# A change to a kernel

A Trainium2 kernel in raw Bass. Each change is traced through the code before it is run; then its result is given, and at the end why.

## The inputs

From the reference program:

~~~python
kernel_name = 'mk_conv_preact_d4_conv_nchw384_r2_eb9fee'
~~~

The reference program's inputs, by name, type and shape:

~~~text
x: float32 [2, 192, 64, 64]
L0_conv_w_qkv: float32 [576, 192]
L0_conv_w_dw3: float32 [576, 1, 3, 3]
L0_conv_w_dw5: float32 [576, 1, 5, 5]
L0_conv_w_dw7: float32 [576, 1, 7, 7]
L0_conv_w_pconv: float32 [576, 1728]
L0_conv_w_proj: float32 [192, 192]
L0_conv_temperature: float32 [8, 1, 1]
L0_conv_attn_scales: float32 [3]
L1_conv_w_qkv: float32 [576, 192]
L2_conv_W_proj: float32 [416, 192]
L2_conv_b_proj: float32 [416]
L2_conv_A_log: float32 [192, 16]
L2_conv_D: float32 [192]
L2_conv_dt_bias: float32 [192]
L2_conv_W_out: float32 [192, 192]
L2_conv_b_out: float32 [192]
L3_conv_w: float32 [192, 1, 7, 7]
L3_conv_b: float32 [192]
~~~

## The kernel

This version passes the check below. Parts that the changes do not touch are left out, as marked.

~~~python
import concourse.bass as bass
from concourse import mybir
from contextlib import ExitStack
F32 = mybir.dt.float32
BF16 = mybir.dt.bfloat16
F16 = mybir.dt.float16
ALU = mybir.AluOpType
ACT = mybir.ActivationFunctionType
AX = mybir.AxisListType.X
B, C, H, W = 2, 192, 64, 64
HW = H * W
HC = C // 2
QKV = 3 * C
# ... lines 14 to 17 left out
NT = 3
KS = [3, 5, 7]
PHASES = 32
BLOCKS = 128
TAPROWS = 56
YS = 3
MD = 3 * PHASES
# ... lines 25 to 27 left out
TAPS0 = 2 * MD
SHIFTED = [0, 1, 2, 5, 6, 7]
BP = 8
UPB = BP // 2
NBATCH = QKV // (2 * BP)
NK = 14
# ... lines 34 to 38 left out
class Arena:
    def __init__(self, mem, size):
        self.mem, self.size, self.at = mem, size, 0
    def take(self, *dims):
        n = 1
        for d in dims:
            n *= d
        v = self.mem[:, self.at:self.at + n]
        self.at += n
        assert self.at <= self.size, (self.at, self.size)
        if len(dims) == 2:
            v = v.rearrange("p (a b) -> p a b", a=dims[0])
        if len(dims) == 3:
            v = v.rearrange("p (a b c) -> p a b c", a=dims[0], b=dims[1])
        return v
    def take16(self, *dims, dt=BF16):
        n = 1
        for d in dims:
            n *= d
        v = self.mem[:, self.at:self.at + n // 2].bitcast(dt)
        self.at += n // 2
        assert self.at <= self.size
        if len(dims) == 2:
            v = v.rearrange("p (a b) -> p a b", a=dims[0])
        if len(dims) == 3:
            v = v.rearrange("p (a b c) -> p a b c", a=dims[0], b=dims[1])
        return v
def pieces(t):
    if t < 2:
        return [(0, t, 0, 128)]
    return [(0, 0, 128, 64), (64, 1, 128, 64)]
# ... lines 70 to 83 left out
def build(nc, inp, out):
    with ExitStack() as ctx:
        SIZE = 53100
        mem = ctx.enter_context(nc.sbuf_tensor("mem", [128, SIZE], F32))
        ps = ctx.enter_context(nc.psum_tensor("ps", [128, 8, 512], F32))
        n_sem = [0]
        def sem(name):
            n_sem[0] += 1
            return ctx.enter_context(nc.semaphore(f"{name}_{n_sem[0]}"))
        sem.norm_steps = [0]
        sem.product = [sem(n) for n in ("product_weights_high_part", "product_weights_low_part", "product_x_high_part",
                                        "product_x_low_part", "product_in_psum", "product_added")]
        sem.product_uses = [0, 0]
        sem.attention = [sem(n) for n in ("attn_consts", "attn_chain", "attn_square_sums", "attn_roots", "attn_k_diagonal",
                                          "attn_k_broadcast", "attn_centred", "attn_exp")]
        sem.attention_steps = [0]
        sem.norm = ([sem("norm_x_loaded") for _ in range(NT)], sem("norm_consts"), sem("norm_moments"),
                    sem("norm_vector_chain"), sem("norm_averaged"), sem("norm_rooted"), sem("norm_var_ready"),
                    [sem("norm_tile_done") for _ in range(NT)])
        def dram(name, shape):
            return nc.dram_tensor(name, shape, F32).ap()
        base_d = nc.dram_tensor("base_phases", [TAPROWS, QKV, PITCH0], F16).ap()
        d_dram = nc.dram_tensor("depthwise_out", [PHASES, 3 * QKV, 4 * BLOCKS], F16).ap()
# ... lines 107 to 109 left out
        xin = inp["x"].rearrange("b c h w -> b c (h w)")
        xout = out.rearrange("b c h w -> b c (h w)")
        ar = Arena(mem, SIZE)
        ident = ar.take(128)
# ... lines 114 to 121 left out
        layer0_depthwise(nc, sem, fresh(), ps, inp, xin, ident, base_d, d_dram, gacc)
        vpx = mem[:, SIZE - NT * HW:SIZE].bitcast(F16).rearrange("p (a f t c) -> p a f t c", a=2, f=PHASES, t=NT)
        early = Arena(mem, SIZE - NT * HW)
        early.at = early.size - 1400
        vt = mem[:, early.at - NT * HW:early.at].bitcast(F16).rearrange("p (a t n) -> p a t n", a=2, t=NT)
        early = (early.take(HH), early.take(2), early.take(3), early.take(HD, HD), early.take(HD), early.take(2, C),
                 early.take16(128, dt=F16))
        layer0_pointwise(nc, sem, fresh(), ps, inp, d_dram, gacc, vpx, early, ident)
        ar = fresh()
        xt = ar.take(NT, HW)
        keep = ar.at
        layer0_attention(nc, sem, fresh(), ps, inp, vpx, vt, early, ident, gacc, attn_w, xin, xt, stats)
# ... lines 134 to 140 stand in the diff
    mv = ar.take(NT, 2)
    sq = ar.take(NT, 1)
# ... lines 143 to 146 left out
    rs = ar.take(NT)
    t1 = ar.take(NT)
    nb = ar.take(NT)
    (loaded, consts, stat_done, chain, averaged, rooted, ready, normed) = sem.norm
    before = sem.norm_steps[0]
    steps = (NT * 8 if ready_stats is None else 0) + NT + 1 + 4 + 7
    sem.norm_steps[0] = before + steps
# ... lines 154 to 169 stand in the diff
            if more_sp is not None:
                more_sp(sp)
        if more_pool is not None:
            @block.gpsimd
            def _(pool):
                more_pool(pool)
        @block.vector
        def _(dve):
            n = [before]
            def step(ins):
                ins.then_inc(chain, 1)
# ... lines 181 to 189 stand in the diff
            if n[0]:
                dve.wait_ge(chain, n[0])
# ... lines 192 to 196 left out
            step(nc.vector.tensor_tensor(sq[:, :, 0], mv[:, :, 0], mv[:, :, 0], ALU.mult))
            nc.vector.tensor_tensor(mv[:, :, 1], mv[:, :, 1], sq[:, :, 0], ALU.add).then_inc(stat_done, 1)
            dve.wait_ge(averaged, L + 1)
            step(nc.vector.tensor_copy(gst, ps[:, 0:NT, 0:2]))
            step(nc.vector.tensor_tensor(msq, gst[:, :, 0], gst[:, :, 0], ALU.mult))
            step(nc.vector.tensor_tensor(var, gst[:, :, 1], msq, ALU.subtract))
            step(nc.vector.tensor_scalar(var, var, EPS_GN, None, ALU.add))
            nc.vector.tensor_copy(t1, var).then_inc(ready, 1)
            dve.wait_ge(rooted, L + 1)
            step(nc.vector.reciprocal(rs, sd))
            step(nc.vector.tensor_tensor(sd, rs, rs, ALU.mult))
            step(nc.vector.tensor_tensor(sd, sd, var, ALU.mult))
            step(nc.vector.tensor_scalar(sd, sd, -0.5, 1.5, ALU.mult, ALU.add))
# ... lines 210 to 221 stand in the diff
        def _(pe):
            pe.wait_ge(consts, 16 * (L + 2))
            pe.wait_ge(stat_done, L + 1)
            for t in range(NT):
                last = linear(nc, ps[:, t, 0:2], gm[:, 0:192], gm[:, 192:384], 0, t, mv, 0, 2)
# ... lines 227 to 249 stand in the diff
    ext = ar.take16(len(SHIFTED), 4, PITCH0, dt=F16)
    win = ar.take16(NWIN, BP, PITCH0, dt=F16)
# ... lines 252 to 262 stand in the diff
    taps_cleared = sem("l0_taps_cleared")
# ... lines 264 to 269 stand in the diff
    base_stored = [sem("l0_base_stored") for _ in range(NSTB)]
    w_loaded = [sem("l0_taps_loaded") for _ in range(NTB)]
# ... lines 272 to 276 left out
    dw_lo = sem("l0_depthwise_low_part")
    d_stored = [sem("l0_depthwise_stored") for _ in range(NSTG)]
# ... lines 279 to 296 left out
    def dense_taps(n):
        return (w32[n % NTB].rearrange("p (c s) -> p c s", s=TAPS0)[0:64 + TAPROWS, :, 0:MD],
                [wh[n % 2][0:64 + TAPROWS, a * WB:a * WB + WB].rearrange("p (c s) -> p c s", s=YS * MD)[:, :, 2 * MD:3 * MD] for a in range(2)])
    def edge_taps(n, q):
        size, pitch = 8 * (q + 1), MD + PHASES - 8 * (q + 1)
        at = MD + 16 * (0, 1, 3)[q]
        src = w32[n % NTB].rearrange("p (c s) -> p c s", s=TAPS0)[0:64 + TAPROWS, :, at:at + 2 * size]
        dst = [wh[n % 2][0:64 + TAPROWS, a * WB + PHASES * q:a * WB + PHASES * q + WB].rearrange("p (c s) -> p c s", s=YS * MD)
               [:, :, 0:2 * pitch].rearrange("p c (o s) -> p c o s", o=2)[:, :, :, 0:size] for a in range(2)]
        return src.rearrange("p c (o s) -> p c o s", o=2), dst
    NTAP = 4
    def dw_banks(u):
        return 2 + 2 * (u % 3)
    def stg_part(n, k, a):
# ... lines 311 to 323 stand in the diff
                sp.dma_start(base_d[4 * g:4 * g + 4, 128 * m:128 * m + width(m)].rearrange("r c n -> c r n"),
                             stb[0:width(m), j % NSTB]).then_inc(base_stored[j % NSTB], 16)
            def store_shifted(m, g):
                if g in SHIFTED:
                    row = 32 + 4 * (g - 5) if g >= 5 else 44 + 4 * g
                    sp.wait_ge(ext_done, shifts_to(m, g))
                    sp.dma_start(base_d[row:row + 4, 128 * m:128 * m + width(m)].rearrange("r c n -> c r n"),
                                 ext[0:width(m), SHIFTED.index(g)]).then_inc(ext_stored[SHIFTED.index(g)], 16)
            def wait_stored(m):
                for slot in range(NSTB):
                    sp.wait_ge(base_stored[slot], 32 * (m + 1))
                for slot in range(len(SHIFTED)):
                    sp.wait_ge(ext_stored[slot], 16 * (m + 1))
            def load_windows(n):
                slot, c0 = n % NWIN, 2 * BP * n
                for t in range(2):
                    sp.dma_start(win[64 * t:64 * t + TAPROWS, slot], base_d[:, c0 + BP * t:c0 + BP * t + BP]).then_inc(win_loaded[slot], 16)
            def store_out(n):
                sp.wait_ge(dw_lo, UPB * (n + 1))
# ... lines 343 to 352 stand in the diff
                    store_shifted(0, g - 1)
            store_shifted(0, 7)
# ... lines 355 to 357 left out
            for n in range(NBATCH):
                if n >= 1:
                    store_out(n - 1)
                if n + 2 < NBATCH:
                    if n >= 1:
                        sp.wait_ge(dw_sum, UPB * n)
                    if (n + 2) % BP == 0:
                        wait_stored((n + 2) // BP)
                    load_windows(n + 2)
# ... lines 367 to 373 stand in the diff
                for h in range(2):
                    if n == PW_AT + 3 * h:
                        sp.wait_ge(base_sum, 2 * 8 * NM)
# ... lines 377 to 385 stand in the diff
                if m:
# ... lines 387 to 392 stand in the diff
                for b in range(B):
                    p = slice(64 * b, 64 * b + 64)
                    nc.tensor.matmul(base_psum(m, g, b), w[p, 1, c0:c0 + width(m)], xn[p, 2, x], start=False, stop=True).then_inc(base_sum, 1)
            def unit(n, k):
                u = UPB * n + k
                if u >= 3:
                    pe.wait_ge(dw_lo, u - 2)
                for pair in (2 * k, 2 * k + 1):
                    for o in (1, 0, 2):
                        lo, hi = 8 * (o == 0), BLOCKS - 8 * (o == 2)
                        for i, (a, xa) in enumerate(((0, 0), (1, 0), (0, 1))):
                            for t in range(2):
# ... lines 405 to 408 left out
                                c0 = a * WB + YS * MD * pair + MD * (0, 2, 1)[o]
# ... lines 410 to 412 left out
            pe.wait_ge(base_loaded, 16)
# ... lines 414 to 425 left out
        def _(act):
# ... lines 427 to 434 left out
            def taps(n):
                act.wait_ge(w_loaded[n % NTB], 32 * (n // NTB + 1))
                if n >= 2:
                    act.wait_ge(dw_sum, UPB * (n - 1))
                else:
                    act.wait_ge(taps_cleared, NTB + 2 * (n + 1))
                src, dst = dense_taps(n)
                nc.scalar.copy(dst[0], src).then_inc(w_hi, 1)
                for q in range(3):
                    src, dst = edge_taps(n, q)
                    nc.scalar.copy(dst[0], src).then_inc(w_hi, 1)
            def unit(n, k):
                u = UPB * n + k
                act.wait_ge(dw_sum, u + 1)
# ... lines 449 to 456 stand in the diff
                    for m, g in base_before(n, k):
                        base(m, g)
                    unit(n, k)
                    if k == 1 and n + 1 < NBATCH:
                        taps(n + 1)
                if n in (PW_AT + 1, PW_AT + 4):
                    h = (n - PW_AT) // 3
                    act.wait_ge(pw_in, 16 * (h + 1))
                    nc.scalar.copy(pw[:, 0, NK // 2 * h:NK // 2 * (h + 1)], pw32).then_inc(pw_hi, 1)
        @block.gpsimd
        def _(pool):
            def shift(m, g):
                if g in SHIFTED:
                    pool.wait_ge(base_lo, 2 * (8 * m + g) + 2)
                    if m:
                        pool.wait_ge(ext_stored[SHIFTED.index(g)], 16 * m)
                    src, dst = grid(stb[0:width(m), (8 * m + g) % NSTB]), grid(ext[0:width(m), SHIFTED.index(g)])
                    if g >= 5:
                        src, dst = src[:, :, :, 0:7], dst[:, :, :, 1:8]
                    else:
                        src, dst = src[:, :, :, 1:8], dst[:, :, :, 0:7]
                    nc.gpsimd.tensor_copy(dst, src).then_inc(ext_done, 1)
            def split_taps(n):
                pool.wait_ge(w_hi, NTAP * (n + 1))
                src, dst = dense_taps(n)
                nc.gpsimd.tensor_tensor(dst[1], src, dst[0], ALU.subtract).then_inc(w_lo, 1)
# ... lines 483 to 489 stand in the diff
                shift(0, g)
            for n in range(NBATCH):
                if n + 1 < NBATCH:
# ... lines 493 to 496 left out
        def _(dve):
# ... lines 498 to 502 left out
            def unit(n, k):
# ... lines 504 to 515 stand in the diff
                    for m, g in base_before(n, k):
                        base(m, g)
                    unit(n, k)
                if n in (PW_AT + 2, PW_AT + 5):
                    h = (n - PW_AT) // 3
                    dve.wait_ge(pw_hi, h + 1)
                    half = slice(NK // 2 * h, NK // 2 * (h + 1))
                    nc.vector.tensor_tensor(pw[:, 1, half], pw32, pw[:, 0, half], ALU.subtract).then_inc(pw_lo, 1)
def layer0_pointwise(nc, sem, ar, ps, inp, d_dram, gacc, vpx, early, ident):
    NSLOT = 3
    pw = ar.take16(2, NK, QKV, dt=F16)
    dbuf = ar.take16(NSLOT, NK * 1024, dt=F16)
    dbuf = dbuf.rearrange("p s (k n) -> p s k n", k=NK)
    qkv = ar.take(2, 2 * C)
    sq = ar.take(2, 2 * C)
    sqsum = ar.take(B, 2 * C)
    ones = ar.take(1)
# ... lines 533 to 538 stand in the diff
    qkv_out = sem("l0_qk_in_sbuf_and_v_high_part")
    gram_sum = sem("l0_gram_in_psum")
    sem.loads = [(d_loaded[k % NSLOT][k // NSLOT], 48 * ((NJ - 1 - k % NSLOT) // NSLOT + 1)) for k in range(2 * NSLOT)]
# ... lines 542 to 547 left out
    sem.wproj = sem("l0_wproj_loaded")
# ... lines 549 to 551 left out
    with nc.Block() as block:
        @block.sync
        def _(sp):
            for j in range(NJ):
                if j >= NSLOT:
# ... lines 557 to 563 stand in the diff
                    sp.dma_start(bm[0:HC], inp["head_mask"]).then_inc(attn_consts, 16)
                    sp.dma_start(temp[0:HC], inp["temperature_rows"]).then_inc(attn_consts, 16)
# ... lines 566 to 570 left out
        def _(pe):
            def pconv(i):
                j, f, b = i // 4, i // 2 % 2, i % 2
                if i >= 2:
# ... lines 575 to 580 stand in the diff
                            d = dbuf[rows, j % NSLOT, k, 512 * f + 256 * a + 128 * b:512 * f + 256 * a + 128 * b + 128]
                            ins = nc.tensor.matmul(ps[:, 2 * (i % 2) + h, 0:HALF], d, pw[rows, wa, k, HALF * h:HALF * h + HALF],
                                                   start=(k == 0 and n == 0), stop=(k == NK - 1 and n == 2))
                ins.then_inc(acc_done, 1)
            def gram(i):
# ... lines 586 to 588 left out
                for h in range(2):
                    ins = nc.tensor.matmul(ps[0:HC, 4 + b, HC * h:HC * h + HC], x[:, h * HC:(h + 1) * HC], x[:, C + h * HC:C + (h + 1) * HC],
                                           start=(f == 0 and h == 0), stop=(f == PHASES - 1), skip_group_check=True)
                ins.then_inc(gram_sum, 1)
# ... lines 593 to 599 stand in the diff
            gram(NBLK - 1)
            pe.wait_ge(sq_added, NBLK)
            for b in range(B):
                for x in range(2):
                    for h in range(2):
                        c0 = C * x + HC * h
                        ins = nc.tensor.matmul(ps[0:HC, 6, 4 * x + 2 * b + h:4 * x + 2 * b + h + 1], sqsum[:, b, c0:c0 + HC], ones,
# ... lines 607 to 609 left out
        def _(dve):
# ... lines 611 to 613 left out
            for i in range(NBLK):
# ... lines 615 to 621 left out
                nc.vector.tensor_tensor(sq[:, i % 2], qkv[:, i % 2], qkv[:, i % 2], ALU.mult).then_inc(squared, 1)
                dve.wait_ge(squared, i + 1)
                nc.vector.tensor_tensor(sqsum[:, i % 2], sqsum[:, i % 2], sq[:, i % 2], ALU.add).then_inc(sq_added, 1)
# ... lines 625 to 643 left out
def layer0_attention(nc, sem, ar, ps, inp, vpx, vt, early, ident, gacc, attn_w, xin, xt, stats):
    x_loaded = sem("l0_x_loaded")
    bm, temp, scl, tri, order, wp, ident16 = early
    attention(nc, sem, ar, ps, inp, ident, gacc, attn_w, 0, (bm, temp, scl, tri, order), (xt, xin, x_loaded), (vpx, vt, ident16))
# ... lines 648 to 665 left out
    product_block(nc, sem, ar, ps, "l0", None, mm, (0, C), 2 * C, xt, stats, x_wait=(x_loaded, 64),
                  parts=(vt[:, 0], vt[:, 1]), scale=1.0, block_of=block_of)
    assert ar.at <= ar.size - 2 * NT * HW - 1400
def attention(nc, sem, ar, ps, inp, ident, gacc, attn_w, layer, constants, load=None, turn=None):
    at = ar.at
# ... lines 671 to 692 left out
    ar.at = at
# ... lines 694 to 697 left out
    with nc.Block() as block:
        @block.sync
        def _(sp):
            if load is not None:
                for t in range(NT):
                    for p0, b, c0, n in pieces(t):
                        sp.dma_start(load[0][p0:p0 + n, t, :], load[1][b, c0:c0 + n, :]).then_inc(load[2], 16)
        @block.tensor
        def _(pe):
# ... lines 707 to 717 left out
            pe.wait_ge(diag_k, layer + 1)
# ... lines 719 to 723 left out
        def _(act):
# ... lines 725 to 728 left out
            act.wait_ge(sums, layer + 1)
# ... lines 730 to 732 left out
            act.wait_ge(centred, layer + 1)
# ... lines 734 to 737 left out
        def _(dve):
# ... lines 739 to 744 left out
            dve.wait_ge(consts, 16 * (6 if layer else 5))
# ... lines 746 to 753 left out
            dve.wait_ge(roots, layer + 1)
            step(V.tensor_scalar(nrm[P_], nrm[P_], 1e-12, None, ALU.max))
            step(V.reciprocal(rcp[P_], nrm[P_]))
            V.tensor_tensor(dg[P_], idb, bc(rcp[P_, 1, :].unsqueeze(2), [HC, BH, HC]), ALU.mult).then_inc(diag_k, 1)
            dve.wait_ge(bcast, layer + 1)
# ... lines 759 to 777 left out
            dve.wait_ge(exped, layer + 1)
            parts = [HD // 2, HD * 2 // 3, HD * 3 // 4] if layer == 0 else [HD]
            for k, top in enumerate(parts):
# ... lines 781 to 789 left out
                dst = wsum if k == 0 else em
# ... lines 791 to 797 left out
def product_block(nc, sem, ar, ps, tag, src, w, ia, ic, xt, stats, x_from=None, x_to=None, x_wait=None, bias=None,
                  parts=None, scale=64.0, block_of=None):
    SCALE = scale
    NK = HW // 512
# ... lines 802 to 809 left out
    sem.product_uses[0] = use + 1
    sem.product_uses[1] = splits + (parts is None)
    k0, q0 = NK * splits, NT * NK * use
    if x_from is not None:
        bias_in = sem(f"{tag}_bias_added")
        loaded = [sem(f"{tag}_residual_loaded") for _ in range(2)]
    elif x_to is not None:
        stored = sem(f"{tag}_stored")
# ... lines 818 to 822 left out
    with nc.Block() as program:
        @program.sync
        def _(sp):
            if x_from is not None:
                sp.wait_ge(x_wait[0], x_wait[1])
            for h in range(4):
                s = slice(1024 * h, 1024 * h + 1024)
                if x_from is not None:
                    if h >= 2:
                        sp.wait_ge(added, q0 + 2 * NT * (h - 1))
                    for t in range(NT):
                        for p0, b, c0, n in pieces(t):
                            sp.dma_start(xr[p0:p0 + n, h % 2, t], x_from[b, c0:c0 + n, s]).then_inc(loaded[h % 2], 16)
                elif x_to is not None:
                    sp.wait_ge(added, q0 + 2 * NT * (h + 1))
                    for t in range(NT):
                        for p0, b, c0, n in pieces(t):
                            sp.dma_start(x_to[b, c0:c0 + n, s], xt[p0:p0 + n, t, s]).then_inc(stored, 16)
# ... lines 841 to 925 left out
def layer1(nc, sem, ar, ps, inp, xt_, x2, ident, gacc, attn_w, stats):
    xn = ar.take(NT, HW)
    at = ar.at
    group_norm(nc, sem, ar, ps, inp, 1, ident, xt_, dst=xn, ready_stats=stats)
    ar.at = at
    SRC = [0, 2, 1]
    NB = HW // 128
    xt = ar.take(2, 2 * C)
# ... lines 934 to 1019 left out
    ar.at = at + 2 * 2 * C + B * 2 * C + 2 * 2 * C + B * 2 * 2 * C + 2 * C + HH
# ... lines 1021 to 1052 left out
def layer2(nc, sem, ar, ps, inp, xt, x2, x2_stored, ident, stats):
    xn = xt
# ... lines 1055 to 1067 left out
    at = ar.at
# ... lines 1069 to 1071 left out
    ar.at = at
# ... lines 1073 to 1075 left out
    ar.at = ring_at
# ... lines 1077 to 1083 left out
    ar.at = at
    loaded = sem("l2_weights")
# ... lines 1086 to 1089 left out
        for dst, src in ((wst[:, 0], inp["w2a"]), (wst[:, 1], inp["w2c"]), (woa, inp["wo2a"]), (woc, inp["wo2c"]),
                          (cols[:, 0:15], inp["cols2"]), (na, inp["alog2"]), (bias_s, inp["bcbias2"])):
# ... lines 1092 to 1095 left out
    norm_at = Arena(ar.mem, ring_at)
    norm_at.at = at
    group_norm(nc, sem, norm_at, ps, inp, 2, ident, xt, more_sp=load_weights, more_pool=convert_selector, ready_stats=stats)
# ... lines 1099 to 1129 left out
    with nc.Block() as block:
# ... lines 1131 to 1230 left out
        def _(dve):
# ... lines 1232 to 1255 left out
            for t in range(NT):
                V.tensor_tensor(cols[:, 5 * t + 1:5 * t + 2], cols[:, 5 * t + 1:5 * t + 2], cols[:, 5 * t + 2:5 * t + 3], ALU.add).then_inc(prep, 1)
            dve.wait_ge(prep, NT + 1)
            V.tensor_scalar(na, na, -1.0, None, ALU.mult).then_inc(prep, 1)
# ... lines 1260 to 1265 left out
    ar.at = ring_at
# ... lines 1267 to 1286 left out
    py = ps[:, 6:8, :]
# ... lines 1288 to 1308 left out
        same = [POOL_STATES[i] + c * N for c in (-1, 0) for i in range(len(slots)) if slots[i] == slots[k]]
        return n - max(i for i in same if i < n)
    with nc.Block() as block:
        @block.sync
        def _(sp):
            def spread(dst, row, t, j, done):
                for h in range(2):
                    b = t if t < 2 else h
                    sp.dma_start(dst[64 * h:64 * h + 64], bc_d[b, row, j * CH:j * CH + CH].partition_broadcast(64)).then_inc(done, 16)
# ... lines 1318 to 1361 left out
        def _(act):
# ... lines 1363 to 1365 left out
            def times_d(t, h):
                act.wait_ge(dx_done, 2 * t + h + 1)
                nc.scalar.activation(half_of(y[:, t], h), half_of(y[:, t], h), ACT.Copy, scale=cols[:, 5 * t + 3:5 * t + 4]).then_inc(yd_done, 1)
# ... lines 1369 to 1412 left out
        def _(pool):
            for t in range(NT):
                for j in range(NCH):
                    if j % 2 == 0:
                        pool.wait_ge(dx_done, 2 * t + j // 2 + 1)
                    for n in range(N):
                        m = count(t, j, n)
                        if n + 2 in POOL_STATES:
                            db = dbx[:, pool_slot(n + 2)]
                            pool.wait_ge(b_loaded[pool_slot(n + 2)], 32 * slot_count(t, j, n + 2))
                            nc.gpsimd.tensor_tensor(db, db, dxs[t % 2][:, bass.ds(j * CH, CH)], ALU.mult).then_inc(dbx_pool, 1)
                        pool.wait_ge(carried, m + 3)
                        pool.wait_ge(c_loaded[n % 4], 32 * (m // 4 + 1))
                        nc.gpsimd.tensor_tensor(hh[:, n % 4, :], hh[:, n % 4, :], cs[:, n % 4, :], ALU.mult).then_inc(hc_pool, 1)
        @block.vector
        def _(dve):
# ... lines 1429 to 1431 left out
            def times_x(t, h):
                dve.wait_ge(z_done, 2 * t + h + 1)
                V.tensor_tensor(half_of(dxs[t % 2], h), half_of(zs[t], h), half_of(y[:, t], h), ALU.mult).then_inc(dx_done, 1)
            def product(t, j, n):
                dve.wait_ge(bsum, vector_count(t, j, n))
                V.tensor_tensor(pb[n % 2], pb[n % 2], halves(dxs[t % 2][:, bass.ds(j * CH, CH)]), ALU.mult).then_inc(dbx_done, 1)
            def scan(t, j, n, first):
# ... lines 1439 to 1449 left out
                V.tensor_tensor_scan(hh[:, n % 4, :], decay, drive, 0.0 if first else hs[:, n:n + 1], ALU.mult, ALU.add).then_inc(scan_done, 1)
            def add_y(t, j, s, h):
                dve.wait_ge(ysum, count(t, j, 0) + 4)
                dve.wait_ge(yd_done, h)
                V.tensor_tensor(s, py, s, ALU.add).then_inc(yadd, 1)
# ... lines 1455 to 1482 left out
    ar.at = at
    bo = cols[:, 0:15].rearrange("p (t k) -> p t k", t=NT)[:, :, 4]
    product_block(nc, sem, ar, ps, "l2", y, wo, (0, 0), C, xt, stats, x_from=x2, x_wait=x2_stored, bias=bo)
def layer3(nc, sem, ar, ps, inp, xt, xout, planes_d, conv_d, stats):
    norm_at = Arena(ar.mem, ar.at + 700)
    norm_at.at = ar.at
# ... lines 1489 to 1491 left out
    WC = BP * YS * M3
    pl = ar.take16(2, TAPROWS * 2 * PLANE, dt=F16)
    cv = pl.rearrange("p a n -> p (a n)").bitcast(F32)[:, 0:NT * HW].rearrange("p (t n) -> p t n", t=NT)
    pl = pl.rearrange("p a (c r h n) -> p a c r h n", r=4, h=2, n=PLANE)
    wh = ar.take16(2, NB3 * WC, dt=F16)
    at = ar.at
    win = ar.take16(NW, BP, PITCH, dt=F16)
    end = ar.at
    ar.at = at
    w32 = [ar.take(3 * WC) for _ in range(2)]
    ar.at = max(ar.at, end)
    at = ar.at
    tmp = ar.take(HW)
    stg = tmp.rearrange("p (k n) -> p k n", k=4)
# ... lines 1506 to 1512 stand in the diff
    x_norm = sem("l3_normalised")
    x_hi = sem("l3_high_part")
    x_lo = sem("l3_low_part")
# ... lines 1516 to 1522 stand in the diff
    NSTG = 4
    conv_stored = [sem("l3_sum_stored") for _ in range(NSTG)]
# ... lines 1525 to 1538 left out
    def taps_of(n, q, o, t, a):
        c0 = (n * BP + q) * YS * M3 + o * M3
# ... lines 1541 to 1543 left out
    def load_taps(sp, i):
        sp.dma_start(w32[i % 2][0:64 + TAPROWS], inp["wd3"][:, 3 * WC * i:3 * WC * (i + 1)]).then_inc(tap_in[i % 2], 16)
# ... lines 1546 to 1548 left out
    rs, nb = group_norm(nc, sem, norm_at, ps, inp, 3, None, xt, apply=False, more_sp=first_taps, ready_stats=stats)
    with nc.Block() as block:
        @block.sync
        def _(sp):
            sp.dma_start(bias, inp["b3"]).then_inc(bias_in, 16)
            for t in range(NT):
                if t < 2:
                    sp.wait_ge(tap_hi, t + 1)
                    sp.wait_ge(tap_lo, t + 1)
                    load_taps(sp, t + 2)
                sp.wait_ge(rows_done, t + 1)
                for p0, b, c0, n in pieces(t):
                    sp.dma_start(planes_d[b, c0:c0 + n].rearrange("c f n -> c (f n)"),
# ... lines 1562 to 1574 stand in the diff
                        sp.dma_start(win[64 * t:64 * t + TAPROWS, n % NW, :, 2 * PLANE * b:2 * PLANE * b + 2 * PLANE],
# ... lines 1576 to 1582 stand in the diff
                        sp.wait_ge(conv_stored[k], 32 * (NB3 // NSTG))
                for p0, b, c0, n in pieces(t):
                    sp.dma_start(cv[p0:p0 + n, t], conv_d[b, c0:c0 + n]).then_inc(conv_in[t], 16)
            for t in range(NT):
                for h in range(2):
                    s = slice(HW // 2 * h, HW // 2 * (h + 1))
                    sp.wait_ge(added, 8 * t + 4 * h + 4)
                    for p0, b, c0, n in pieces(t):
                        sp.dma_start(xout[b, c0:c0 + n, s], xt[p0:p0 + n, t, s]).then_inc(out_stored, 16)
            sp.wait_ge(out_stored, 128)
        @block.tensor
        def _(pe):
            for n in range(NB3):
# ... lines 1596 to 1601 left out
                for h in range(2):
                    for o in range(YS):
                        for i, (a, xa) in enumerate(((0, 0), (1, 0), (0, 1))):
                            for j in range(4):
                                for t in range(2):
                                    x = win[64 * t:64 * t + TAPROWS, n % NW, 4 * h + j].rearrange("p (b h n) -> p b h n", b=B, h=2)
# ... lines 1608 to 1613 left out
        def _(act):
            def normalise(t):
                for r in range(4):
                    if t:
                        act.wait_ge(x_lo, 4 * t - 3 + r)
# ... lines 1619 to 1625 stand in the diff
                act.wait_ge(x_lo, 4 * (t + 1))
                nc.scalar.copy(grid(pl[:, k, 8:11])[:, :, :, 1:8], grid(pl[:, k, 5:8])[:, :, :, 0:7]).then_inc(shifted, 1)
            normalise(0)
            taps(0)
            for t in range(NT):
                shift_right(t)
                if t + 1 < NT:
                    normalise(t + 1)
                taps(t + 1)
            for n in range(NB3):
                act.wait_ge(conv_sum, n + 1)
                if n >= NSTG:
                    act.wait_ge(conv_stored[n % NSTG], 32 * (n // NSTG))
                nc.scalar.copy(stg[:, n % NSTG, :].rearrange("p (t n) -> p t n", t=2), ps[:, bank(n):bank(n) + 2, :]).then_inc(conv_out, 1)
                act.wait_ge(conv_out, n + 1)
                for b in range(B):
                    dst = conv_d[b, CB * n:CB * n + CB].rearrange("(g j) (f n) -> (j f) g n", j=4, f=M3)
                    act.dma_start(dst, stg[:, n % NSTG, :].rearrange("p (g b n) -> p g b n", g=4, b=B)[:, :, b]).then_inc(conv_stored[n % NSTG], 16)
        @block.gpsimd
        def _(pool):
            def taps(i):
# ... lines 1647 to 1649 left out
                nc.gpsimd.tensor_tensor(wh[q, 1, s], w32[i % 2][q], wh[q, 0, s], ALU.subtract).then_inc(tap_lo, 1)
# ... lines 1651 to 1653 left out
        def _(dve):
# ... lines 1655 to 1657 left out
            def rows(t):
                k = t % 2
                dve.wait_ge(shifted, 2 * (t + 1))
# ... lines 1661 to 1667 left out
                V.memset(pl[:, k, :, 0, :, 0:8], 0.0).then_inc(zeroed, 1)
                V.memset(pl[:, k, :, 3, :, 136:144], 0.0).then_inc(zeroed, 1)
# ... lines 1670 to 1676 stand in the diff
                    dve.wait_ge(x_hi, 4 * t + r + 1)
                    V.tensor_tensor(main_rows(t, r, 1), phase_rows(r), main_rows(t, r, 0), ALU.subtract).then_inc(x_lo, 1)
                dve.wait_ge(x_lo, 4 * t + 4)
                V.tensor_copy(grid(pl[:, k, 11:14])[:, :, :, 0:7], grid(pl[:, k, 0:3])[:, :, :, 1:8]).then_inc(shifted, 1)
# ... lines 1681 to 1685 left out
            for t in range(NT):
                V.tensor_scalar(xt[:, t], xt[:, t], bias[:, t:t + 1], None, ALU.add).then_inc(biased, 1)
            for t in range(NT):
                dve.wait_ge(biased, t + 1)
                dve.wait_ge(conv_in[t], conv_base[t] + 16 * len(pieces(t)))
# ... lines 1691 to 1695 left out
def layouts(v):
# ... lines 1697 to 1708 left out
    wd = np.zeros((2, TAPROWS, QKV // 2, TAPS0), f)
# ... lines 1710 to 1776 left out
~~~

## The check

Each version is built for the chip and then run in the instruction-level simulator with its race detector on. The run must end, and the outputs must be finite and agree with the reference within bounds. A version can fail by a data race, a semaphore race, a deadlock, NaN or inf, wrong values, a read of memory that it has not written, or a refusal by the build. The simulator fills memory that was never written with NaN and refuses most reads of bytes that still belong to an earlier tile.

## Change 1, to the kernel above

~~~diff
--- before.py
+++ after.py
@@ -134,7 +134,7 @@
         x2_stored = layer1(nc, sem, fresh(), ps, inp, xt, x2, ident, gacc, attn_w, stats)
         layer2(nc, sem, fresh(), ps, inp, xt, x2, x2_stored, ident, stats)
         layer3(nc, sem, fresh(), ps, inp, xt, xout, planes_d, conv_d, stats)
-def group_norm(nc, sem, ar, ps, inp, layer, ident, xt, x_dram=None, dst=None, phased=None, apply=True,
+def group_norm(nc, sem, ar, ps, inp, layer, ident, xt, x_dram=None, dst=None, apply=True,
                more_sp=None, more_pool=None, ready_stats=None):
     gm = ar.take(2 * 192)
     stats = ar.take(NT * 8, 6)
@@ -154,16 +154,17 @@
     stats = stats if ready_stats is None else ready_stats
     dst = xt if dst is None else dst
     L = layer
-    def by_phase(t, r):
-        return (phased[:, t, :].rearrange("p (f r y x) -> p f r y x", f=8, r=4, y=16)[:, :, r],
-                xt[:, t, :].rearrange("p (y r x f) -> p f r y x", y=16, r=4, x=8)[:, :, r])
+    if x_dram is not None:
+        rest_loaded = [sem("norm_x_rest_loaded") for _ in range(2)]
     with nc.Block() as block:
         @block.sync
         def _(sp):
             if x_dram is not None:
-                for t in range(NT):
-                    for p0, b, c0, n in pieces(t):
-                        sp.dma_start(xt[p0:p0 + n, t, :], x_dram[b, c0:c0 + n, :]).then_inc(loaded[t], 16)
+                for t in range(2):
+                    sp.dma_start(xt[:, t, :], x_dram[t, 0:128, :]).then_inc(loaded[t], 16)
+                for h in range(2):
+                    s = slice(HW // 2 * h, HW // 2 * (h + 1))
+                    sp.dma_start(xt[0:64, 2, s], x_dram[0, 128:192, s]).then_inc(rest_loaded[h], 16)
             if L == 0:
                 sp.dma_start(ident, inp["ident"]).then_inc(consts, 16)
             sp.dma_start(gm, inp["gmat"]).then_inc(consts, 16)
@@ -181,9 +182,11 @@
                 n[0] += 1
                 dve.wait_ge(chain, n[0])
             for t in range(NT):
-                if x_dram is not None:
-                    dve.wait_ge(loaded[t], 16 * len(pieces(t)))
+                if x_dram is not None and t < 2:
+                    dve.wait_ge(loaded[t], 16)
                 for k in range(8 if ready_stats is None else 0):
+                    if t == 2 and k % 4 == 0:
+                        dve.wait_ge(rest_loaded[k // 4], 32)
                     last = nc.vector.bn_stats(stats[:, t * 8 + k, :], xt[:, t, 512 * k:512 * k + 512])
                     last.then_inc(chain, 1)
                     n[0] += 1
@@ -210,12 +213,7 @@
             step(nc.vector.tensor_tensor(rs, rs, sd, ALU.mult))
             step(nc.vector.tensor_tensor(nb, gst[:, :, 0], rs, ALU.mult))
             step(nc.vector.tensor_scalar(nb, nb, -1.0, None, ALU.mult))
-            if phased is not None:
-                for t in range(2):
-                    for r in range(4):
-                        o, x = by_phase(t, r)
-                        nc.vector.tensor_scalar(o, x, rs[:, t:t + 1], nb[:, t:t + 1], ALU.mult, ALU.add).then_inc(normed[t], 1)
-            elif apply:
+            if apply:
                 nc.vector.tensor_scalar(dst[:, 0], xt[:, 0], rs[:, 0:1], nb[:, 0:1], ALU.mult, ALU.add).then_inc(normed[0], 1)
                 nc.vector.tensor_scalar(dst[:, 1], xt[:, 1], rs[:, 1:2], nb[:, 1:2], ALU.mult, ALU.add).then_inc(normed[1], 1)
         @block.tensor
@@ -227,23 +225,22 @@
             last.then_inc(averaged, 1)
         @block.scalar
         def _(act):
+            if x_dram is not None:
+                for h in range(2):
+                    s = slice(HW // 2 * h, HW // 2 * (h + 1))
+                    act.dma_start(xt[64:128, 2, s], x_dram[1, 128:192, s]).then_inc(rest_loaded[h], 16)
             act.wait_ge(ready, L + 1)
             nc.scalar.activation(sd, var, ACT.Sqrt).then_inc(rooted, 1)
             act.wait_ge(chain, before + steps)
-            if phased is not None:
-                for r in range(4):
-                    o, x = by_phase(2, r)
-                    nc.scalar.activation(o, x, ACT.Identity, bias=nb[:, 2:3], scale=rs[:, 2:3]).then_inc(normed[2], 1)
-            elif apply:
+            if apply:
                 nc.scalar.activation(dst[:, 2], xt[:, 2], ACT.Identity, bias=nb[:, 2:3],
                                      scale=rs[:, 2:3]).then_inc(normed[2], 1)
     return rs, nb
 def layer0_depthwise(nc, sem, ar, ps, inp, xin, ident, base_d, d_dram, spare):
     xn = ar.take(NT, HW)
-    at = ar.at
-    raw = ar.take(NT, HW)
-    group_norm(nc, sem, ar, ps, inp, 0, ident, raw, x_dram=xin, phased=xn)
-    ar.at = at
+    norm_at = Arena(ar.mem, ar.at + 700)
+    norm_at.at = ar.at
+    ar.at += 700
     NM, NSTB, NWIN, NSTG, NTB = 5, 4, 3, 3, 3
     w = spare.rearrange("p a c -> p (a c)").rearrange("p (a c) -> p a c", a=2)
     stb = ar.take16(NSTB, 4, PITCH0, dt=F16)
@@ -252,11 +249,15 @@
     WB = BP * YS * MD
     w32 = [ar.take(BP * TAPS0) for _ in range(NTB)]
     wh = [ar.take16(2 * WB + MD, dt=F16) for _ in range(2)]
+    raw = ar.mem[:, ar.at:ar.at + NT * HW].rearrange("p (t n) -> p t n", t=NT)
     stg = [ar.take16(2 * BP, 4 * BLOCKS, dt=F16) for _ in range(NSTG)]
     pw = xn.rearrange("p t n -> p (t n)")[:, 0:NK * QKV].bitcast(F16).rearrange("p (a k n) -> p a k n", a=2, k=NK)
     pw32 = xn.rearrange("p t n -> p (t n)")[:, NK * QKV:NK * QKV + NK // 2 * QKV].rearrange("p (k n) -> p k n", n=QKV)
     PW_AT = 28
     base_loaded = sem("l0_base_weights")
+    x_vector = sem("l0_x_normalised_by_vector")
+    x_scalar = sem("l0_x_normalised_by_scalar")
+    sem.first_rows = sem("l0_first_depthwise_rows_loaded")
     pw_in = sem("l0_pconv_weights_loaded")
     pw_hi = sem("l0_pconv_weights_high")
     pw_lo = sem("l0_pconv_weights_low")
@@ -264,6 +265,7 @@
     ext_cleared = sem("l0_shifted_cleared")
     ext_done = sem("l0_base_shifted")
     ext_stored = [sem("l0_shifted_stored") for _ in SHIFTED]
+    sem.shifted = (ext_stored, 16 * NM)
     base_sum = sem("l0_base_in_psum")
     base_hi = sem("l0_base_high_part")
     base_lo = sem("l0_base_low_part")
@@ -311,13 +313,30 @@
         return stg[n % NSTG][0:MD, :, 256 * a:256 * a + 256].rearrange("p (t q) n -> p t q n", t=2)[:, :, 2 * k:2 * k + 2]
     def dw_psum(u):
         return ps[0:MD, dw_banks(u):dw_banks(u) + 2, :].rearrange("p t (q n) -> p t q n", q=2)
+    def load_taps(sp, n):
+        for t in range(2):
+            sp.dma_start(w32[n % NTB][64 * t:64 * t + TAPROWS], inp["wd"][TAPROWS * t:TAPROWS * (t + 1), n * BP * TAPS0:(n + 1) * BP * TAPS0]
+                         ).then_inc(w_loaded[n % NTB], 16)
+    def first_loads(sp):
+        sp.dma_start(w, inp["wbase"]).then_inc(base_loaded, 16)
+        sp.wait_ge(taps_cleared, NTB)
+        for n in range(NTB):
+            load_taps(sp, n)
+    def clear(pool):
+        for k in range(NTB):
+            nc.gpsimd.memset(w32[k][32:64], 0.0).then_inc(taps_cleared, 1)
+        pool.wait_ge(taps_cleared, NTB)
+        for k in range(2):
+            for a in range(2):
+                nc.gpsimd.memset(wh[k][:, a * WB:a * WB + WB + MD * a].bitcast(F32), 0.0).then_inc(taps_cleared, 1)
+        nc.gpsimd.memset(ext.rearrange("p s r n -> p (s r n)").bitcast(F32), 0.0).then_inc(ext_cleared, 1)
+    rs, nb = group_norm(nc, sem, norm_at, ps, inp, 0, ident, raw, x_dram=xin, apply=False, more_sp=first_loads, more_pool=clear)
+    def by_phase(t, g):
+        return (xn[:, t, 512 * g:512 * g + 512].rearrange("p (r y x) -> p r y x", r=4, y=16),
+                raw[:, t].rearrange("p (y r x f) -> p f r y x", y=16, r=4, x=8)[:, g])
     with nc.Block() as block:
         @block.sync
         def _(sp):
-            def load_taps(n):
-                for t in range(2):
-                    sp.dma_start(w32[n % NTB][64 * t:64 * t + TAPROWS], inp["wd"][TAPROWS * t:TAPROWS * (t + 1), n * BP * TAPS0:(n + 1) * BP * TAPS0]
-                                 ).then_inc(w_loaded[n % NTB], 16)
             def store_base(m, g):
                 j = 8 * m + g
                 sp.wait_ge(base_lo, 2 * j + 2)
@@ -343,10 +362,6 @@
                 for k in range(3):
                     sp.dma_start(d_dram[:, QKV * k + 2 * BP * n:QKV * k + 2 * BP * (n + 1)], stg[n % NSTG][PHASES * k:PHASES * (k + 1)]
                                  ).then_inc(d_stored[n % NSTG], 16)
-            sp.dma_start(w, inp["wbase"]).then_inc(base_loaded, 16)
-            sp.wait_ge(taps_cleared, NTB)
-            for n in range(NTB):
-                load_taps(n)
             for g in range(8):
                 store_base(0, g)
                 if g:
@@ -367,7 +382,7 @@
                 if n + NTB < NBATCH:
                     sp.wait_ge(w_lo, NTAP * (n + 1))
                     sp.wait_ge(w_hi, NTAP * (n + 1))
-                    load_taps(n + NTB)
+                    load_taps(sp, n + NTB)
                 for m, g in base_steps(n):
                     store_base(m, g)
                     store_shifted(m, g)
@@ -377,9 +392,16 @@
                         if h:
                             sp.wait_ge(pw_lo, 1)
                         sp.dma_start(pw32, inp["pw"][:, NK // 2 * h:NK // 2 * (h + 1)]).then_inc(pw_in, 16)
-            store_out(NBATCH - 1)
+            n = NBATCH - 1
+            for k in range(UPB):
+                sp.wait_ge(dw_lo, UPB * n + k + 1)
+                for q in range(3):
+                    for t in range(2):
+                        c0 = 2 * BP * n + BP * t + 2 * k
+                        sp.dma_start(d_dram[:, QKV * q + c0:QKV * q + c0 + 2], stg[n % NSTG][PHASES * q:PHASES * (q + 1), BP * t + 2 * k:BP * t + 2 * k + 2]
+                                     ).then_inc(d_stored[n % NSTG], 16)
             for k in range(NSTG):
-                sp.wait_ge(d_stored[k], 48 * (NBATCH // NSTG))
+                sp.wait_ge(d_stored[k], 48 * (NBATCH // NSTG) + (48 * (2 * UPB - 1) if k == n % NSTG else 0))
         @block.tensor
         def _(pe):
             def base(m, g):
@@ -387,6 +409,9 @@
                     pe.wait_ge(base_lo, 2 * (8 * m + g))
                 elif g >= 3:
                     pe.wait_ge(base_lo, 2 * (g - 2))
+                if m == 0:
+                    pe.wait_ge(x_vector, 2 * (g + 1))
+                    pe.wait_ge(x_scalar, g + 1)
                 c0, x = 128 * m, slice(512 * g, 512 * g + 512)
                 for b in range(B):
                     nc.tensor.matmul(base_psum(m, g, b), w[:, 0, c0:c0 + width(m)], xn[:, b, x], start=True, stop=False)
@@ -449,8 +474,15 @@
                 if k == 0 and n >= NSTG:
                     act.wait_ge(d_stored[n % NSTG], 48 * (n // NSTG))
                 nc.scalar.copy(stg_part(n, k, 0), dw_psum(u)).then_inc(dw_hi, 1)
+            def normalise(g):
+                o, x = by_phase(2, g)
+                nc.scalar.activation(o, x, ACT.Identity, bias=nb[:, 2:3], scale=rs[:, 2:3]).then_inc(x_scalar, 1)
+            for g in range(3):
+                normalise(g)
             taps(0)
             for g in range(8):
+                if g + 3 < 8:
+                    normalise(g + 3)
                 base(0, g)
             for n in range(NBATCH):
                 for k in range(UPB):
@@ -483,7 +515,6 @@
                 for q in range(3):
                     src, dst = edge_taps(n, q)
                     nc.gpsimd.tensor_tensor(dst[1], src, dst[0], ALU.subtract).then_inc(w_lo, 1)
-            nc.gpsimd.memset(ext.rearrange("p s r n -> p (s r n)").bitcast(F32), 0.0).then_inc(ext_cleared, 1)
             split_taps(0)
             pool.wait_ge(ext_cleared, 1)
             for g in range(8):
@@ -504,12 +535,15 @@
                 u = UPB * n + k
                 dve.wait_ge(dw_hi, u + 1)
                 nc.vector.tensor_tensor(stg_part(n, k, 1), dw_psum(u), stg_part(n, k, 0), ALU.subtract).then_inc(dw_lo, 1)
-            for k in range(NTB):
-                nc.vector.memset(w32[k][32:64], 0.0).then_inc(taps_cleared, 1)
-            for k in range(2):
-                for a in range(2):
-                    nc.vector.memset(wh[k][:, a * WB:a * WB + WB + MD * a].bitcast(F32), 0.0).then_inc(taps_cleared, 1)
+            def normalise(g):
+                for t in range(2):
+                    o, x = by_phase(t, g)
+                    nc.vector.tensor_scalar(o, x, rs[:, t:t + 1], nb[:, t:t + 1], ALU.mult, ALU.add).then_inc(x_vector, 1)
+            for g in range(3):
+                normalise(g)
             for g in range(8):
+                if g + 3 < 8:
+                    normalise(g + 3)
                 base(0, g)
             for n in range(NBATCH):
                 for k in range(UPB):
@@ -533,6 +567,7 @@
     assert ar.at <= ar.size - NT * HW - 1400
     bm, temp, scl, tri, order, wp, ident16 = early
     NJ = PHASES // 2
+    FIRST = 4
     HALF = QKV // 2
     d_loaded = [[sem("l0_depthwise_loaded") for _ in range(2)] for _ in range(NSLOT)]
     acc_done = sem("l0_pconv_done")
@@ -557,7 +592,10 @@
                     sp.wait_ge(acc_done, 4 * (j - NSLOT + 1))
                 for f in range(2):
                     src, dst = d_dram[2 * j + f], dbuf[:, j % NSLOT, :, 512 * f:512 * f + 512]
-                    sp.dma_start(dst[:, 0:NK - 1], src[0:128 * (NK - 1)].rearrange("(k p) n -> p k n", p=128)).then_inc(d_loaded[j % NSLOT][f], 16)
+                    k0 = FIRST if j == 0 and f == 0 else 0
+                    if k0:
+                        sp.dma_start(dst[:, 0:k0], src[0:128 * k0].rearrange("(k p) n -> p k n", p=128)).then_inc(sem.first_rows, 16)
+                    sp.dma_start(dst[:, k0:NK - 1], src[128 * k0:128 * (NK - 1)].rearrange("(k p) n -> p k n", p=128)).then_inc(d_loaded[j % NSLOT][f], 16)
                     for h in range(2):
                         sp.dma_start(dst[64 * h:64 * h + 64, NK - 1], src[128 * (NK - 1):3 * QKV]).then_inc(d_loaded[j % NSLOT][f], 16)
                 if j == NSLOT:
@@ -575,6 +613,8 @@
                     pe.wait_ge(qkv_out, i - 1)
                     pe.wait_ge(v_lo, i - 1)
                 for k in range(NK):
+                    if i == 0 and k == FIRST:
+                        pe.wait_ge(d_loaded[0][0], 48)
                     for n, (a, wa) in enumerate(((0, 0), (0, 1), (1, 0))):
                         for h in range(2):
                             rows = slice(64 * h, 64 * h + 64) if k == NK - 1 else slice(0, 128)
@@ -593,7 +633,10 @@
             for i in range(NBLK):
                 if i % 2 == 0:
                     j = i // 4
-                    pe.wait_ge(d_loaded[j % NSLOT][i // 2 % 2], 48 * (j // NSLOT + 1))
+                    if i:
+                        pe.wait_ge(d_loaded[j % NSLOT][i // 2 % 2], 48 * (j // NSLOT + 1))
+                    else:
+                        pe.wait_ge(sem.first_rows, 16)
                 pconv(i)
                 if i:
                     gram(i - 1)
@@ -1506,7 +1549,8 @@
     bias = ar.take(NT)
     NPIECE = NB3 // 3
     bias_in = sem("l3_bias_loaded")
-    tap_in = [sem("l3_taps_loaded") for _ in range(2)]
+    used = sem.shifted[1]
+    tap_in = sem.shifted[0][3:5]
     tap_hi = sem("l3_taps_high_part")
     tap_lo = sem("l3_taps_low_part")
     zeroed = sem("l3_unused_borders_cleared")
@@ -1516,7 +1560,7 @@
     columns = sem("l3_mirrored_columns")
     shifted = sem("l3_shifted_planes")
     rows_done = sem("l3_mirrored_rows")
-    stored = [sem("l3_planes_stored") for _ in range(NT)]
+    stored = sem.shifted[0][0:NT]
     win_in, win_base = [v for v, _ in sem.loads[0:NW]], [n for _, n in sem.loads[0:NW]]
     conv_sum = sem("l3_sum_in_psum")
     conv_out = sem("l3_sum_in_sbuf")
@@ -1562,13 +1606,13 @@
                                  pl[p0:p0 + n, t % 2].rearrange("p c r h n -> p (c r h n)")).then_inc(stored[t], 16)
             sp.wait_ge(tap_hi, NPIECE)
             sp.wait_ge(tap_lo, NPIECE)
-            sp.wait_ge(stored[0], 16)
-            sp.wait_ge(stored[1], 16)
+            sp.wait_ge(stored[0], used + 16)
+            sp.wait_ge(stored[1], used + 16)
             for n in range(NB3):
                 if n >= NW:
                     sp.wait_ge(conv_sum, n - NW + 1)
                 if CB * n == 128:
-                    sp.wait_ge(stored[2], 32)
+                    sp.wait_ge(stored[2], used + 32)
                 for t in range(2):
                     for b in range(B):
                         c0 = CB * n + BP * t
@@ -1576,7 +1620,7 @@
                                      planes_d[b, c0:c0 + BP].rearrange("c f n -> f c n")).then_inc(win_in[n % NW], 16)
             for k in range(NSTG):
                 sp.wait_ge(conv_stored[k], 32 * (128 // CB // NSTG))
-            sp.wait_ge(stored[2], 32)
+            sp.wait_ge(stored[2], used + 32)
             for t in range(NT):
                 if t == 2:
                     for k in range(NSTG):
@@ -1619,7 +1663,7 @@
                     nc.scalar.activation(phase_rows(r).rearrange("p f (y x) -> p f y x", x=8), natural(xt[:, t], r), ACT.Identity,
                                          bias=nb[:, t:t + 1], scale=rs[:, t:t + 1]).then_inc(x_norm, 1)
             def taps(i):
-                act.wait_ge(tap_in[i % 2], 16 * (i // 2 + 1))
+                act.wait_ge(tap_in[i % 2], used + 16 * (i // 2 + 1))
                 nc.scalar.copy(wh[0:64 + TAPROWS, 0, 3 * WC * i:3 * WC * (i + 1)], w32[i % 2][0:64 + TAPROWS]).then_inc(tap_hi, 1)
             def shift_right(t):
                 k = t % 2
@@ -1670,7 +1714,7 @@
             for t in range(NT):
                 k = t % 2
                 if t == 2:
-                    dve.wait_ge(stored[0], 16)
+                    dve.wait_ge(stored[0], used + 16)
                 for r in range(4):
                     dve.wait_ge(x_norm, 4 * t + r + 1)
                     V.tensor_copy(main_rows(t, r, 0), phase_rows(r)).then_inc(x_hi, 1)
~~~

### Trace

**1. Hunks in order.**
- `group_norm` loses `phased`. It gains `rest_loaded[2]`, x loads split over SP and ACT queues, and a stats wait per half of tile 2.
- `layer0_depthwise` keeps a 700-word norm arena. `raw` now lies on the bytes of `stg`. New semaphores are `x_vector`, `x_scalar`, `sem.first_rows` and the alias `sem.shifted`.
- `load_taps`, `first_loads` and `clear` move into the norm block through `more_sp` and `more_pool`.
- Normalisation becomes `normalise(g)` on ACT and DVE, and PE gains waits for m = 0.
- The last depthwise store is split into 24 DMAs.
- `layer0_pointwise` loads the first four k-rows under their own semaphore.
- `layer3` reuses five `ext_stored` semaphores with base `used`.

**2. x loads.** `pieces(0)` and `pieces(1)` are (0, t, 0, 128), which the new `xt[:, t, :]` from `x_dram[t, 0:128, :]` matches. Tile 2: SP writes rows 0:64 from batch 0 and ACT writes rows 64:128 from batch 1, each in halves of 2048. Each `rest_loaded[h]` gets 16 + 16, and DVE waits for 32, so neither DMA alone can meet it. Stats slice k covers 512k to 512k+511. k = 0..3 is half 0 and k = 4..7 is half 1, so `rest_loaded[k // 4]` guards the right bytes. Layers 1 to 3 pass `ready_stats`, so the k loop is empty there and the undefined `rest_loaded` is never touched. `steps` is still 24 + 3 + 1 + 4 + 7 = 39, with no chain increment added or removed.

**3. Norm arena.** The printed takes are gm 384, stats 144, mv 6, sq 3, rs, t1 and nb 9, that is 546 words; the few small ones left out are shaped by NT. 700 is enough, as in layer 3's arena of the same size. `ar.at += 700` keeps `rs` and `nb` alive. The whole layer's space total depends on PITCH0 and on `fresh()`, which are left out; growth is 700 words.

**4. `raw` over `stg`.** `raw` is 3·4096 = 12288 words. `stg` is 3·16·512 fp16 = 12288 words. The spans coincide, so `raw` does not touch `wh`, `w32`, `win` or `ext`, which are taken before it. Can a `stg` write overtake a read of `raw`? The first writer is ACT's `nc.scalar.copy(stg_part(n, k, 0), ...)` after `dw_sum`. PE's depthwise unit 0 needs windows made from all eight base groups, and PE's `base(0, 7)` waits `x_vector` 16 and `x_scalar` 8. Those are the completions of the last reads of `raw` on DVE and ACT. `dw_sum` comes from PE after that wait, so ACT's write is ordered after DVE's reads too. DVE's later write of the low half waits `dw_hi`.

**5. Phase views.** The destination is `xn[:, t, 512g:512g+512]` as (r y x) = 4·16·8 = 512. The source is (y r x f) to f r y x, taken at `[:, g]`, giving [r, y, x] with steps 64, 256, 8. The old code wrote the same (f r y x) layout, with r fixed instead of f. Both operands are SBUF fp32 with three free dims.

**6. PE gates and progress.** DVE increments `x_vector` twice per g, so 2(g+1) means both tiles of group g. ACT gives g+1. Tile 2 is ACT's, tiles 0 and 1 DVE's, which matches what `base` reads. Can this jam? ACT runs normalise 0, 1, 2, then `taps(0)`, normalise 3, base 0, and so on. PE base 0 needs only group 0. PE base 3 needs `base_lo` 2 and group 3, and both engines issue normalise 3 before their base 0. At g = 4, normalise 7 precedes base 4, and PE base 7 needs base 4's low part. No cycle appears. `taps(0)` needs `taps_cleared` and tap loads, both issued in the norm block.

**7. Moved clears.** Pool clears `w32[k][32:64]` three times, and SP's `sp.wait_ge(taps_cleared, NTB)` precedes the tap DMAs, whose rows 32:55 overlap. Pool then waits 3 itself before the `wh` clears, so the first three counts can only be the `w32` ones. `wh[0]` gives 4 and 5, `wh[1]` gives 6 and 7; ACT waits 5 and 7. Slices are 0..2303 and 2304..4703 fp16, disjoint, and even for the fp32 view. Pool touches SBUF only. The `ext` clear stays before the shifts through `ext_cleared`. Nothing that DVE's removed memsets ordered is left without this semaphore.

**8. PSUM.** Norm uses banks 0 to 2, read by DVE into `gst`. PE's first base write waits `x_vector` 2, which DVE raises after that read.

**9. Last store.** NBATCH = 576/16 = 36, so n = 35, slot 2. DVE's unit k raises `dw_lo` to 140 + k + 1, the awaited value. DVE's `dw_hi` wait puts the high half before it. Channels BP·t + 2k and +1 match `stg_part`'s (t q) index with q = 8, and `c0` = 560 + 8t + 2k matches in DRAM. Slot 2 total: 11 earlier batches · 48 = 528, plus 4·3·2·16 = 384, is 912. The wait is 576 + 48·7 = 912. ACT's slot wait at n = 35 is 528, met by the earlier batches alone.

**10. Pointwise.** For j = 0, f = 0, rows 0:512 count on `first_rows`. Rows 512:1664 (nine groups) and the two half-row loads give 48 on `d_loaded[0][0]`. PE waits `first_rows` 16, then 48 at k = 4. i = 1 uses the same f and follows on PE. i = 2 waits `d_loaded[0][1]`. The totals in `sem.loads` remain 48 per fill.

**11. Reused semaphores.** Each `ext_stored` slot is raised once per m, 5·16 = 80 = `used`; at n + 2 = 32, `wait_stored(4)` waits for 80. In layer 3, `stored[0]` ends at 96, `stored[1]` at 96 and `stored[2]` at 112, and the waits add `used` to 16, 16 and 32. `tap_in` waits 96 and 112 for pieces i and i + 2. Slices 0:3 and 3:5 do not overlap. Every printed wait on these is adjusted; Pool's tap wait in layer 3 is left out. Semaphore count: five new ones, five gone.

**12. Weighing.** No fault was found. The riskiest new access is the `stg` write over `raw`; `pe.wait_ge(x_vector, 2 * (g + 1))` with its `x_scalar` partner closes it through `dw_sum`. Remaining risk lies in left-out lines, namely the space total and unseen waits. The forecast is that the version will pass.

Verdict before the run: it passes the check (chance of passing: 88 in 100).

### Result

The version passed the check. It also gave the right result on a Trainium2 chip.

## Why change 1 passed

A near version failed with a data race:

~~~text
RaceCondition: Serialization hazard (Pool instruction with Q7 core 0 writing SBUF partitions 32-47 then Pool instruction with Q7 core 2 writing SBUF partitions 32-47): the earlier instruction is Pool instruction #7 and engine Pool is only synchronized with Pool instructions through #4 when the current instruction issues; two Q7 cores both reading, or both writing, the same 16 SBUF partitions at the same time can corrupt data and hang the Pool engine (seen on trn2 hardware). Make the Pool engine wait for the earlier instruction's completion before it issues the current one.
Earlier instruction:
[cut]
~~~

From that version to this one:

~~~diff
--- before.py
+++ after.py
@@ -326,4 +326,5 @@
         for k in range(NTB):
             nc.gpsimd.memset(w32[k][32:64], 0.0).then_inc(taps_cleared, 1)
+        pool.wait_ge(taps_cleared, NTB)
         for k in range(2):
             for a in range(2):
~~~

The place where it could most easily have broken is the new `clear(pool)`. `nc.gpsimd.memset(w32[k][32:64], 0.0)` starts at partition 32; `nc.gpsimd.memset(wh[k][:, ...])` starts at 0. The two write different bytes, but the Q7 cores are counted from the operand's start partition: core 0 serves partitions 32-47 in the first, core 2 in the second. The Trainium skill (GPSIMD engine reference) says that consecutive Pool instructions are no barrier between cores. The message adds the rule that decides: two cores both writing the same 16 partitions at once can corrupt data and hang the Pool engine.

`pool.wait_ge(taps_cleared, NTB)` keeps it right. Only the three `w32` memsets can have brought the count to 3 by then, so the wait means that all have finished. The near version differs by that line alone. Its message names core 0, then core 2, on partitions 32-47, with Pool synchronised only through #4 while #7 is outstanding. Instruction #7 is likely the third `w32` memset and the later one the first `wh` memset.

In the kernel before the change these memsets ran on `nc.vector`, so no Q7 cores were involved. The remaining clears, of `wh` and `ext`, start at partition 0, so each partition keeps one core.

The trace in hindsight. Step 7 touches the deciding line, "Pool then waits 3 itself before the `wh` clears", but uses it only to show which memsets supply the first three counts. The operands' start partitions, 32 and 0, and the cores they select are never examined, and step 12 names the `stg` write over `raw` as riskiest. The verdict was therefore right without this hazard having been examined. Recounted: 39 steps, 546 words, 12288 words, 912, 80, 96 and 112 all hold. Step 4 rests, without saying so, on left-out lines for the first window loads and PE's order; step 8 likewise takes from left-out lines that PE's first PSUM write is a base one, though its wait holds for whichever bank `base_psum` names. The build settles the space total, and the pass the unseen Pool tap wait in layer 3, for this checker; the chip run gave right results.

To carry over. When clears move from the Vector engine to Pool, compare the start partitions of neighbouring Pool instructions. Where they differ and the partitions overlap, look for a wait on the earlier one's completion, even if the bytes are disjoint.
